# A change to a kernel

A Trainium2 kernel in raw Bass. Each change is traced through the code before it is run; then its result is given, and at the end why.

## The inputs

The reference program's inputs, by name, type and shape:

~~~text
L0_attn_hidden_states: float32 [2, 512, 256]
L0_attn_Wq: float32 [256, 256]
L0_attn_Wk: float32 [256, 256]
L0_attn_Wv: float32 [256, 256]
L0_attn_Wb: float32 [256, 16]
L0_attn_bb: float32 [16]
L0_attn_Wo: float32 [256, 256]
L0_ffn_gate_w: float32 [64, 256]
L0_ffn_w_gate: float32 [64, 96, 256]
L0_ffn_w_up: float32 [64, 96, 256]
L0_ffn_w_down: float32 [64, 256, 96]
L1_attn_Wq: float32 [256, 256]
L1_attn_bq: float32 [256]
L1_attn_Wk: float32 [256, 256]
L1_attn_bk: float32 [256]
L1_attn_Wv: float32 [256, 256]
L1_attn_bv: float32 [256]
L1_attn_Wo: float32 [256, 256]
L1_attn_bo: float32 [256]
L1_ffn_gate_w: float32 [8, 256]
L1_ffn_w1: float32 [8, 512, 256]
L1_ffn_w2: float32 [8, 256, 512]
L1_ffn_w3: float32 [8, 512, 256]
~~~

## The kernel

This version passes the check below. Parts that the changes do not touch are left out, as marked.

~~~python
from contextlib import ExitStack
import numpy as np
import concourse.bass as bass
from concourse import mybir
ALU = mybir.AluOpType
ACT = mybir.ActivationFunctionType
F32 = mybir.dt.float32
BF16 = mybir.dt.bfloat16
U32 = mybir.dt.uint32
I32 = mybir.dt.int32
AX = mybir.AxisListType
P = 128
N, D = 1024, 256
NT = N // P
KT = D // P
T = 512
H, HD = 16, 16
# ... lines 18 to 27 left out
SCALE = HD ** -0.5
EPS = 1e-5
E0, F0, K0 = 64, 96, 8
# ... lines 31 to 39 left out
def build_kernel(nc, a, out):
    with ExitStack() as ctx:
        def sb(name, shape, dt=F32):
            return ctx.enter_context(nc.sbuf_tensor(name, shape, dt))
        def sem(name):
            return ctx.enter_context(nc.semaphore(name))
        scores = ctx.enter_context(nc.psum_tensor("scores", [P, 2, 3 * 512], F32))
        misc = ctx.enter_context(nc.psum_tensor("misc", [P, 2, 512], F32))
        X = sb("X", [P, NT, D])
        xnT = sb("xnT", [P, KT, N])
# ... lines 50 to 56 left out
        identf = cf[:, 0:128]
# ... lines 58 to 60 left out
        onesf = cf[:, 1160:1161]
# ... lines 62 to 69 left out
        s_var, s_std, s_xn = sem("variance"), sem("std"), sem("xn_tile")
        s_tr, s_xnT = sem("transposed"), sem("xnT_quarter")
# ... lines 72 to 91 left out
            def link(ins):
                count[0] += 1
                ins.then_inc(s, 1)
                eng.wait_ge(s, count[0])
            return link
        def dve_norm(dve, link, n, xn, tiles=range(NT)):
            lo, hi = tiles.start, tiles.stop
            for t in tiles:
                ins = nc.vector.bn_stats(stats[:, t, :], X[:, t, :])
            link(ins)
            for t in tiles:
                ins = nc.vector.bn_aggr(mv[:, t, :], stats[:, t, :])
            ins.then_inc(s_var, 1)
            dve.wait_ge(s_std, n + 1)
            link(nc.vector.reciprocal(rstd[:, lo:hi], std[:, lo:hi]))
            for t in tiles:
                nc.vector.tensor_scalar(xn[:, t, :], X[:, t, :], mv[:, t, 0:1], rstd[:, t:t + 1],
                                        ALU.subtract, ALU.mult).then_inc(s_xn, 1)
        def act_std(act, n, tiles=range(NT)):
            lo, hi = tiles.start, tiles.stop
            act.wait_ge(s_var, n + 1)
            nc.scalar.activation(std[:, lo:hi], mv[:, lo:hi, 1], ACT.Sqrt, bias=eps[:, 0:1]).then_inc(s_std, 1)
        def pe_transposes(pe, n, src, ready, pairs=range(NT // 2)):
            for p in pairs:
                ready(p)
                if 4 * n + p - 1 > 0:
                    pe.wait_ge(s_xnT, 4 * n + p - 1)
                for k in range(KT):
                    for t in range(2):
                        c = (2 * k + t) * P
                        ins = nc.tensor.transpose(misc[:, p % 2, c:c + P],
                                                  src[:, 2 * p + t, k * P:(k + 1) * P], identf)
                ins.then_inc(s_tr, 1)
        def act_transposes(act, n, pairs=range(NT // 2)):
            for p in pairs:
                act.wait_ge(s_tr, 4 * n + p + 1)
                nc.scalar.copy(xnT[:, :, 2 * P * p:2 * P * (p + 1)],
                               misc[:, p % 2, :].rearrange("p (k n) -> p k n", k=KT)).then_inc(s_xnT, 1)
        def xn_ready(pe, l):
            return lambda p: pe.wait_ge(s_xn, NT * l + 2 * p + 2)
        with ExitStack() as att:
            def sba(name, shape, dt=F32):
                return att.enter_context(nc.sbuf_tensor(name, shape, dt))
# ... lines 135 to 222 left out
            with nc.Block() as block:
                @block.tensor
                def _(pe):
                    pe.wait_ge(s_w, 16 * 8)
                    pe_transposes(pe, 0, AO, xn_ready(pe, 0))
                    pe.wait_ge(s_xnT, 4)
                    def project(w):
                        c, (hg, b) = w % 2, unit(w // 2)
                        if w >= 3:
                            pe.wait_ge(s_rf, w)
                        for rot in range(2):
                            to = scores[:, w, rot * 512:rot * 512 + T] if w < 2 else misc[:, rot, :]
                            for k in range(KT):
                                ins = nc.tensor.matmul(to, wqk[:, 2 * c + rot, k, hg * P:(hg + 1) * P],
                                                       xnT[:, k, b * T:(b + 1) * T],
                                                       start=(k == 0), stop=(k == KT - 1))
                        ins.then_inc(s_pj, 1)
# ... lines 240 to 305 left out
                    def turn_g(u):
                        pe.wait_ge(s_ng, u + 1)
                        nc.tensor.transpose(scores[0:GH * NI, 1, 1024:1024 + P], ng[:], identf).then_inc(s_gt, 1)
# ... lines 309 to 326 left out
                    def join(u, q):
# ... lines 328 to 332 left out
                        for h in range(GH):
                            x = h * NI + it
                            if li == 1:
                                ins = nc.tensor.matmul(misc[0:64, 1, 64 * h:64 * h + 64], T1[64:128, q % 2, h, :],
                                                       XT[64:128, x, 64:128], start=True, stop=True)
                                continue
                            for lo, hi in PAIRS:
                                if lo.start == 0:
                                    nc.tensor.matmul(misc[hi, 1, 32 * h:32 * h + 32], turned[hi, :, x],
                                                     T1[hi, q % 2, h, 0:32], start=True, stop=True, skip_group_check=True,
                                                     tile_position=(hi.start, hi.start))
                                ins = nc.tensor.matmul(misc[lo, 1, 32 * h:32 * h + 32], T1[hi, q % 2, h, 0:32],
# ... lines 345 to 347 left out
                    def solve(u):
                        last = u + 1 == UNITS
                        for it in range(NI):
                            if it:
                                pe.wait_ge(s_uv, 4 * u + it)
                                for hh in range(2):
                                    for jt in range(it):
                                        for g in range(4):
                                            h = 4 * hh + g
                                            ins = nc.tensor.matmul(misc[32 * g:32 * g + 32, 0, hh * P:(hh + 1) * P],
# ... lines 358 to 364 left out
                                for hh in range(2):
                                    ins = nc.tensor.transpose(misc[:, 0, hh * P:(hh + 1) * P],
                                                              bankT[:, hh * P:(hh + 1) * P], identf)
                                ins.then_inc(s_st1, 1)
                            pe.wait_ge(s_r, 4 * u + it + 1)
                            for hh in range(2):
                                for g in range(4):
                                    h = 4 * hh + g
                                    ins = nc.tensor.matmul(misc[32 * g:32 * g + 32, 1, hh * P:(hh + 1) * P],
# ... lines 374 to 382 left out
                            for hh in range(2):
                                ins = nc.tensor.transpose(misc[:, 1, hh * P:(hh + 1) * P],
                                                          bankT[:, 256 + hh * P:256 + (hh + 1) * P], identf)
                            ins.then_inc(s_ut, 1)
                    def attend(u, hh):
                        pe.wait_ge(s_fa, use(1, u) + 4 * (hh + 1))
                        for jt in range(NI):
                            for g in range(4):
                                h, o = 4 * hh + g, OFF[jt]
                                ins = nc.tensor.matmul(misc[32 * g:32 * g + 32, hh, jt * P:T], U[:, jt, h, :],
                                                       Eu(u)[:, h, o:o + T - jt * P], start=(jt == 0),
                                                       stop=(jt == NI - 1), skip_group_check=True)
                        ins.then_inc(s_o, 1)
                    def turn_outputs(u, hh):
                        pe.wait_ge(s_oc, 2 * u + hh + 1)
                        for it in range(NI):
                            ins = nc.tensor.transpose(misc[:, hh, it * P:(it + 1) * P], bankT[:, it * P:(it + 1) * P], identf)
# ... lines 400 to 410 left out
                    project(2)
                    pe.wait_ge(s_mr, 2)
                    key_scores(0, [0, 1])
                    project(3)
                    key_scores(0, [2, 3, 4])
                    project(4)
                    key_scores(0, [5, 6, 7])
                    project(5)
                    project(6)
                    denominators(0)
                    project(7)
# ... lines 422 to 471 left out
                    pe_transposes(pe, 1, AO, lambda p: pe.wait_ge(s_ao, 2 * UNITS))
                    pe.wait_ge(s_xnT, 8)
                    pe.wait_ge(s_wol, 16)
                    for t in range(NT):
                        if t >= 2:
                            pe.wait_ge(s_xw, t - 1)
                        for k in range(KT):
                            ins = nc.tensor.matmul(misc[:, t % 2, 0:D], xnT[:, k, t * P:(t + 1) * P],
# ... lines 480 to 482 left out
                def _(dve):
# ... lines 484 to 487 left out
                    dve_norm(dve, link, 0, AO)
# ... lines 489 to 491 left out
                    def rotate_and_split(w):
                        dve.wait_ge(s_pj, w + 1)
                        a0, a1 = ropes[:, 0, :], ropes[:, 1, :]
                        straight, swapped = (scores[:, w, 0:T], scores[:, w, 512:512 + T]) if w < 2 else (misc[:, 0, :], misc[:, 1, :])
                        nc.vector.tensor_tensor(a0, straight, cosT, ALU.mult)
                        ins = nc.vector.tensor_tensor(a1, swapped, sinT, ALU.mult)
                        link(ins)
                        nc.vector.sem_inc(s_rf, 1)
                        link(nc.vector.tensor_tensor(a0, a0, a1, ALU.add))
# ... lines 501 to 510 left out
                    link(nc.vector.tensor_tensor(bcol, bcol, bb[:].unsqueeze(1).to_broadcast([P, NT, H]), ALU.add))
                    def maxima(u, m, slot):
                        c, h = m // 8, m % 8
                        dve.wait_ge(s_sa, 16 * u + m + 1)
                        nc.vector.tensor_reduce(bm[:, c, h, :],
                                                scores[:, slot, 0:WIDE].rearrange("p (a n) -> p a n", n=P),
                                                AX.X, ALU.max).then_inc(s_fd, 1)
# ... lines 518 to 520 left out
                        for it in range(NI):
                            first = ROWAT[it] // P
                            ins = nc.vector.tensor_reduce(
                                nm[:, c, :].rearrange("p (h i) -> p h i", i=NI)[:, :, it],
                                bm[:, c, :, first:first + it + 1], AX.X, ALU.max, negate=True)
# ... lines 526 to 549 left out
                    def scale(u):
# ... lines 551 to 557 left out
                        link(nc.vector.scalar_tensor_tensor(
                            out=ng[:].rearrange("p (h i) -> p h i", i=NI),
                            in0=den[:].rearrange("p (h i) -> p h i", i=NI), scalar=-1.0, in1=beta,
                            op0=ALU.mult, op1=ALU.mult))
# ... lines 562 to 569 left out
                    def invert(u):
                        link(nc.vector.tensor_tensor(
                            LB[:], LB[:], G[:].unsqueeze(1).to_broadcast([P, SB, SB]), ALU.mult))
                        Yc = Y[:].rearrange("p (c two) i -> p two c i", two=2)
                        done = {0: inverted[0], 1: inverted[0]}
                        for k in range(SB - 1):
# ... lines 576 to 578 left out
                            for x, n in parities:
# ... lines 580 to 582 left out
                                nc.vector.tensor_tensor(
                                    part, Yc[:, x, 0:n, k:k + 1].to_broadcast([P, n, w]),
                                    LB[:, k:k + 1, k + 1:SB].to_broadcast([P, n, w]), ALU.mult).then_inc(s_inv, 1)
                                inverted[0] += 1
                                products[x] = part, inverted[0]
                            for x, n in parities:
# ... lines 589 to 591 left out
                                nc.vector.tensor_tensor(below, below, part, ALU.add).then_inc(s_inv, 1)
# ... lines 593 to 599 left out
                    def scaled_sums(u, q):
# ... lines 601 to 605 left out
                        g_ = ng[:].rearrange("p (h i) -> p h i", i=NI)[:, :, it].unsqueeze(2)
                        for hi in (slice(64, 128),) if li else (PAIRS[0][1], PAIRS[1][1]):
                            ins = nc.vector.tensor_tensor(
                                T1[hi, q % 2, :, 0:n], misc[hi, 0, 0:GH * n].rearrange("p (h n) -> p h n", h=GH),
                                g_[hi].to_broadcast([hi.stop - hi.start, GH, n]), ALU.mult)
                        ins.then_inc(s_t1, 1)
                    def solved(u):
                        hg, b = unit(u)
                        for it in range(NI):
                            v = VB[:, b * NI + it, hg * P:(hg + 1) * P].rearrange("p (h d) -> p h d", d=HD)
                            g_ = ng[:].rearrange("p (h i) -> p h i", i=NI)[:, :, it].unsqueeze(2).to_broadcast([P, GH, HD])
                            r = R[:, :, 0:HD]
                            if it:
                                dve.wait_ge(s_s, 3 * u + it)
                                nc.vector.tensor_copy(bankT[:, 0:256], misc[:, 0, 0:256]).then_inc(s_sn, 1)
                                dve.wait_ge(s_st1, 3 * u + it)
                                link(nc.vector.tensor_tensor(
                                    r, misc[:, 0, 0:2 * P].rearrange("p (h d) -> p h d", d=32)[:, :, 0:HD], g_, ALU.mult))
                                nc.vector.tensor_tensor(r, r, v, ALU.add).then_inc(s_r, 1)
# ... lines 625 to 627 left out
                            nc.vector.tensor_copy(bankT[:, 256:512], misc[:, 1, 0:256]).then_inc(s_un, 1)
# ... lines 629 to 631 left out
                            nc.vector.tensor_copy(U[:, it, :, 0:HD],
                                                  misc[:, 1, 0:2 * P].rearrange("p (h d) -> p h d", d=32)[:, :, 0:HD]
                                                  ).then_inc(s_uv, 1)
                    def outputs(u):
                        hg, b = unit(u)
                        for hh in range(2):
                            dve.wait_ge(s_ot, 2 * u + hh + 1)
                            o4 = misc[:, hh, :].rearrange("p (i g d) -> p i g d", i=NI, g=4)
# ... lines 640 to 643 left out
                            nc.vector.tensor_tensor(
                                AO[:, b * NI:(b + 1) * NI, c:c + 4 * HD].rearrange("p i (g d) -> p i g d", g=4),
                                o4[:, :, :, 0:HD], rec[:].unsqueeze(3).to_broadcast([P, NI, 4, HD]),
                                ALU.mult).then_inc(s_ao, 1)
# ... lines 648 to 671 left out
                    for t in range(NT):
                        dve.wait_ge(s_wo, t + 1)
                        nc.vector.tensor_tensor(X[:, t, :], misc[:, t % 2, 0:D], X[:, t, :], ALU.add).then_inc(s_xw, 1)
                    dve.wait_ge(s_xw, NT)
                @block.scalar
                def _(act):
                    act.wait_ge(s_eps, 1)
                    act_std(act, 0)
                    act_transposes(act, 0)
                    for t in range(NT):
                        act.wait_ge(s_v, t + 1)
                        nc.scalar.copy(VB[:, t, :], misc[:, t % 2, 0:D + H]).then_inc(s_vc, 1)
                    def rows(u, c):
# ... lines 685 to 687 left out
                        nc.scalar.copy(mrow[:, c, :], scores[0:96, c, WIDE:WIDE + 64].bitcast(BF16)).then_inc(s_mr, 1)
                    def exps(u, c, h):
                        k = use(c, u) + h
                        act.wait_ge(s_sc, k + 1)
                        nc.scalar.activation(Eu(u)[:, h, :], scores[:, k % 2, 0:WIDE], ACT.Exp,
                                             scale=SCALE).then_inc(s_fa, 1)
                    def key_softmax(u):
# ... lines 695 to 699 left out
                        for s in range(2):
                            for it in range(NI):
                                to, of = diagonal_block(u, s, it)
                                nc.scalar.copy(to, of).then_inc(s_ga, 1)
                        act.wait_ge(s_den, u + 1)
                        nc.scalar.copy(bankD[:], scores[:, 1, 0:512]).then_inc(s_dc, 1)
                    def fill_XT(u, s):
                        rows = slice(SB * s, SB * (s + 1))
                        nc.scalar.copy(XT[rows, :, rows], turned[rows].rearrange("p i e -> p e i")).then_inc(s_xt, 1)
                    def joined(u, q):
# ... lines 710 to 713 left out
                        if li == 1:
                            ins = nc.scalar.copy(xt[0:64, :, 64:128],
                                                 misc[0:64, 1, :].rearrange("p (h n) -> p h n", h=GH))
                        else:
                            nc.scalar.copy(xr[32:64, :, 0:32],
                                           misc[32:64, 1, 0:256].rearrange("p (h n) -> p h n", h=GH))
                            for lo, hi in PAIRS:
                                ins = nc.scalar.copy(xt[lo, :, hi],
                                                     misc[lo, 1, 0:256].rearrange("p (h n) -> p h n", h=GH))
                        ins.then_inc(s_lv, 1)
                    def copy_outputs(u, hh):
# ... lines 725 to 727 left out
                        nc.scalar.copy(bankT[:], misc[:, hh, :]).then_inc(s_oc, 1)
# ... lines 729 to 760 left out
                    act_transposes(act, 1)
                @block.gpsimd
                def _(pool):
# ... lines 764 to 771 left out
                    pool.wait_ge(s_xn, NT)
# ... lines 773 to 795 left out
                def _(sp):
                    sp.dma_start(X[:], a["x"].rearrange("(t p) d -> p t d", p=P)).then_inc(s_x, 16)
# ... lines 798 to 843 left out
                    sp.dma_start(X[:], a["x"].rearrange("(t p) d -> p t d", p=P)).then_inc(s_x, 16)
        w13 = sb("w13", [P, E1, KT, 2 * F1])
        w2 = sb("w2", [P, E1, FT, D])
        w1 = sb("w_lin", [P, 4, KT, D])
        bias = sb("bias_lin", [P, 3, KT])
        bo = sb("bo", [P, D])
        s_lw = sem("lin_weights")
        ig = sb("gather_slots", [P, NT, K0], U32)
        w8 = sb("w8", [P, NT, K0])
        NG = 16
        s_gb = [sem(f"rows_moved{j}") for j in range(NG)]
        s_acc0 = sem("row_added")
        gb = sb("gb", [P, NG, D])
        def levels(j):
            return NT if j < K0 else 0
        def gather_at(g):
            return (g % NT, g // NT) if g < NG else ((g - NG) // (K0 - 2), 2 + (g - NG) % (K0 - 2))
        with ExitStack() as moe:
            def sbm(name, shape, dt=F32):
                return moe.enter_context(nc.sbuf_tensor(name, shape, dt))
            xn = sbm("xn_moe", [P, NT, D])
# ... lines 865 to 874 left out
            m8 = sbm("m8", [P, NT, K0])
            V8g = sbm("V8g", [P, NT, K0])
            V8s = sbm("V8s", [P, NT, K0])
            isc = sbm("scatter_slots", [P, NT, K0], U32)
# ... lines 879 to 885 left out
            yb = xnT[:].rearrange("p k n -> p (k n)").rearrange("p (y t d) -> p y t d", y=NY, t=2)
# ... lines 887 to 900 left out
            with nc.Block() as block:
                @block.tensor
                def _(pe):
                    pe_transposes(pe, 2, xn, xn_ready(pe, 1))
                    pe.wait_ge(s_xnT, 12)
                    pe.wait_ge(s_gw, 16)
                    for t in range(NT):
                        for k in range(KT):
                            ins = nc.tensor.matmul(scores[:, 0, t * E0:(t + 1) * E0], xnT[:, k, t * P:(t + 1) * P],
# ... lines 910 to 918 left out
                    def turn(j, i):
                        pe.wait_ge(s_lx[j], (i + 1) * 16)
                        for k in range(KT):
                            for t in range(2):
                                c = (2 * k + t) * P
                                ins = nc.tensor.transpose(misc[:, j % 2, c:c + P], xg[:, j, t, k * P:(k + 1) * P], identf)
                        ins.then_inc(s_t, 1)
# ... lines 926 to 932 left out
                    def turn_hidden(j, e):
                        pe.wait_ge(s_h, e + 1)
                        for t in range(2):
                            ins = nc.tensor.transpose(scores[0:F0, j % 2, 512 + t * P:512 + (t + 1) * P],
                                                      hid[:, j % 2, t, :], identf)
# ... lines 938 to 947 left out
                    def body(i, first, last):
                        for j in range(NB):
                            e = NB * i + j
                            if not (last and j == NB - 1):
                                turn((j + 1) % NB, i + (j + 1) // NB)
# ... lines 953 to 960 left out
                    turn(0, 0)
# ... lines 962 to 966 left out
                def _(dve):
                    link = chain(dve, s_dv2)
                    dve_norm(dve, link, 1, xn)
# ... lines 970 to 972 left out
                    link(nc.vector.tensor_reduce(mx[:], lg, AX.X, ALU.max))
                    nc.vector.tensor_tensor(pr[:], lg, mx[:].unsqueeze(2).to_broadcast(bc), ALU.subtract).then_inc(s_sub, 1)
                    dve.wait_ge(s_ex, 1)
                    link(nc.vector.tensor_reduce(mx[:], pr[:], AX.X, ALU.add))
                    link(nc.vector.reciprocal(mx[:], mx[:]))
                    link(nc.vector.tensor_tensor(pr[:], pr[:], mx[:].unsqueeze(2).to_broadcast(bc), ALU.mult))
# ... lines 979 to 988 left out
                    link(nc.vector.tensor_scalar(slot[:], rk, float(CAP), -1.0, ALU.min, ALU.add))
                    link(nc.vector.tensor_scalar(val[:], rk, float(CAP), None, ALU.is_le))
                    link(nc.vector.tensor_tensor(slot[:], slot[:], base0.unsqueeze(1).to_broadcast(bc), ALU.add))
                    link(nc.vector.tensor_scalar(slot[:], slot[:], -1.0, BIG, ALU.mult, ALU.add))
                    link(nc.vector.tensor_tensor(Vg[:], slot[:], selb[:], ALU.mult))
                    link(nc.vector.tensor_tensor(Vs[:], Vg[:], val[:], ALU.mult))
# ... lines 995 to 998 left out
                    nc.vector.tensor_scalar(isc[:], V8s[:], -1.0, BIG, ALU.mult, ALU.add).then_inc(s_idx, 1)
                    nc.vector.tensor_scalar(ig[:], V8g[:], -1.0, BIG, ALU.mult, ALU.add).then_inc(s_idx, 1)
                    link(nc.vector.tensor_tensor(pr[:], pr[:], val[:], ALU.mult))
                    for g in range(NT * K0):
                        t, k = g // K0, g % K0
                        if g >= 2:
                            dve.wait_ge(s_pk, g - 1)
                        nc.vector.scalar_tensor_tensor(
                            out=pick[:, g % 2, :], in0=Vg[:, t, :], scalar=V8g[:, t, k:k + 1], in1=pr[:, t, :],
                            op0=ALU.is_equal, op1=ALU.mult, accum_out=w8[:, t, k:k + 1]).then_inc(s_pk, 1)
                    dve.wait_ge(s_pk, NT * K0)
# ... lines 1010 to 1016 left out
                    def body(i, first, last):
                        for j in range(NB):
# ... lines 1019 to 1021 left out
                            nc.vector.tensor_tensor(hid[:, j % 2], sg[:, j % 2], up, ALU.mult).then_inc(s_h, 1)
# ... lines 1023 to 1031 left out
                def _(act):
                    act_std(act, 1)
                    act_transposes(act, 2)
                    act.wait_ge(s_sub, 1)
                    nc.scalar.activation(pr[:], pr[:], ACT.Exp).then_inc(s_ex, 1)
                    for i, name in enumerate(("wk1", "wv1", "wq1", "wo1")):
                        act.dma_start(w1[:, i], a[name].rearrange("(k p) n -> p k n", p=P)).then_inc(s_lw, 16)
                    for i, name in enumerate(("bk1", "bv1", "bq1")):
                        act.dma_start(bias[:, i, :], a[name].rearrange("(k p) -> p k", p=P),
                                     allow_slow_non_contiguous=True).then_inc(s_lw, 16)
                    act.dma_start(bo[:], a["bo1"].partition_broadcast(P)).then_inc(s_lw, 16)
# ... lines 1043 to 1045 left out
                    def copy_hidden(j, e):
                        act.wait_ge(s_th0, e + 1)
                        nc.scalar.copy(hT[:, j % 2, :], scores[0:F0, j % 2, 512:512 + CAP]).then_inc(s_hc0, 1)
                    def copy_rows(j, e):
                        act.wait_ge(s_t, e + 1)
                        nc.scalar.copy(xgT[:, j % 2].rearrange("p k n -> p (k n)"), misc[:, j % 2, :]).then_inc(s_xt0, 1)
# ... lines 1052 to 1065 left out
                def _(pool):
                    pool.wait_ge(s_idx, 2)
                    pool.wait_ge(s_zf, 16 * NZ)
                    for k in range(K0):
                        for t in range(NT):
                            pool.indirect_dma_start(
                                out=xbuf, out_offset=bass.IndirectOffsetOnAxis(ap=isc[:, t, k:k + 1], axis=0),
                                in_=xn[:, t, :], in_offset=None, bounds_check=E0 * CAP - 1,
                                oob_is_err=False).then_inc(s_gb[k], 16)
                    for j in range(NY):
                        pool.wait_ge(s_st[j], 16 * ((E0 - K0) // NY + (j == 0)))
                    for g in range(NG):
                        t, k = gather_at(g)
                        if g == NT:
                            pool.wait_ge(s_st[1], 16 * ((E0 - K0) // NY + 1))
                        rows = (E0 - K0 + 1 + k) * CAP
# ... lines 1082 to 1086 left out
                def _(sp):
# ... lines 1088 to 1091 left out
                    def load_rows(j, e):
                        if isinstance(e, int) and e < K0:
# ... lines 1094 to 1113 left out
                                load_weights((j // GE + NW - 2) % NW, NW * i + j // GE + NW - 2)
                            if not (first and j < 2):
                                store((j - 2) % NB, e - 2)
                    steps(sp.Fori, E0 // NB, body)
                    store(NB - 2, E0 - 2)
                    store(NB - 1, E0 - 1)
                    for j in range(NY):
                        sp.wait_ge(s_st[j], 16 * (E0 // NY))
        with ExitStack() as lin:
# ... lines 1123 to 1132 stand in the diff
                sem("lin_projected"), sem("lin_low"), sem("lin_phi"), sem("lin_context"),
                sem("lin_out"), sem("lin_added"), sem("lin_chain"))
            with nc.Block() as block:
                @block.gpsimd
                def _(pool):
                    for g in range(NG, NT * K0):
                        t, k = gather_at(g)
                        pool.wait_ge(s_acc0, g - NG + 1)
                        pool.indirect_dma_start(
                            out=gb[:, g % NG, :], out_offset=None, in_=ybuf,
                            in_offset=bass.IndirectOffsetOnAxis(ap=ig[:, t, k:k + 1], axis=0),
                            bounds_check=E0 * CAP - 1, oob_is_err=True).then_inc(s_gb[g % NG], 16)
# ... lines 1145 to 1187 stand in the diff
                    def add_gathered(g):
                        t, k = gather_at(g)
                        dve.wait_ge(s_gb[g % NG], 16 * (g // NG + 1 + levels(g % NG)))
                        if k:
# ... lines 1192 to 1242 stand in the diff
                return ffn.enter_context(nc.sbuf_tensor(name, shape, dt))
            xn = sbf("xn_ffn", [P, NT, D])
            gate1 = sbf("gate1", [P, KT, E1])
            bc = [P, NT, E1]
            pr = sbf("probs1", bc)
            mx = sbf("mx1", [P, NT])
            m8 = sbf("m81", bc)
            i8 = sbf("i81", bc, U32)
            f8 = sbf("f81", bc)
# ... lines 1252 to 1282 left out
            assert K1 * NT == NG
# ... lines 1284 to 1293 left out
            with nc.Block() as block:
                @block.sync
                def _(sp):
# ... lines 1297 to 1312 left out
                        body(t, t % 2)
                    with sp.Fori(2, TL // 2 - 1) as i:
                        body(2 * i, 0)
                        body(2 * i + 1, 1)
                    for t in range(TL - 3, TL):
                        body(t, t % 2)
                    store(TL - 1, (TL - 1) % 2)
                    sp.wait_ge(s_acc, NT * K1)
                    sp.dma_start(out.rearrange("(t p) d -> p t d", p=P), X[:]).then_inc(s_out, 16)
# ... lines 1322 to 1329 stand in the diff
                            ins = nc.tensor.matmul(misc[:, 0, t * E1:(t + 1) * E1], xnT[:, k, t * P:(t + 1) * P],
                                                   gate1[:, k, :], start=(k == 0), stop=(k == KT - 1))
                    ins.then_inc(s_lg, 1)
                    pe.wait_ge(s_sel, 1)
                    for q in range(NT):
                        nc.tensor.matmul(scores[:, 0, T:T + E1], onesb, selb[:, q, :], start=(q == 0), stop=(q == NT - 1))
                    for t in range(NT):
                        for q in range(t + 1):
# ... lines 1338 to 1343 left out
                    def turn_x(t, j):
# ... lines 1345 to 1350 left out
                        for k in range(KT):
                            ins = nc.tensor.transpose(misc[:, 1, k * P:(k + 1) * P], xg[:, j, k * P:(k + 1) * P], identf)
                        ins.then_inc(s_xt, 1)
                    def project(t, j, e, g, s):
                        for k in range(KT):
                            ins = nc.tensor.matmul(scores[:, j, g * F1:(g + 1) * F1], xgT[:, j, k, :],
                                                   w13[:, bass.ds(e, 1), k, g * F1:(g + 1) * F1].rearrange("p e n -> p (e n)"),
                                                   start=(k == 0), stop=(k == KT - 1))
                        ins.then_inc(s, 1)
                    def turn_h(t, j):
# ... lines 1361 to 1363 left out
                        for f in range(FT):
                            ins = nc.tensor.transpose(scores[:, j, 2 * F1 + f * P:2 * F1 + (f + 1) * P],
                                                      hid[:, j, f * P:(f + 1) * P], identf)
                        ins.then_inc(s_th, 1)
                    def down(t, j, e):
# ... lines 1369 to 1371 left out
                        for f in range(FT):
                            ins = nc.tensor.matmul(misc[:, 0, 0:D], hT[:, j, f * P:(f + 1) * P],
# ... lines 1374 to 1378 left out
                    def body(t, j):
# ... lines 1380 to 1385 left out
                        project(t, j, e, 0, s_g)
                        if not (isinstance(t, int) and t == 0):
                            turn_h(t - 1, 1 - j)
                        project(t, j, e, 1, s_u)
                        if not (isinstance(t, int) and t == 0):
                            down(t - 1, 1 - j, expert(t - 1))
                    turn_x(0, 0)
                    pairs_of_tiles(pe.Fori, body)
                    turn_h(TL - 1, (TL - 1) % 2)
# ... lines 1395 to 1402 stand in the diff
                        act.wait_ge(s_xt, t + 1)
                        if not (isinstance(t, int) and t < 2):
                            act.wait_ge(s_u, t - 1)
                        nc.scalar.copy(xgT[:, j].rearrange("p k n -> p (k n)"), misc[:, 1, 0:KT * P]).then_inc(s_xc, 1)
                    def body(t, j):
                        if not (isinstance(t, int) and t + 1 == TL):
                            copy_x(t + 1, 1 - j)
                        act.wait_ge(s_g, t + 1)
                        if not (isinstance(t, int) and t < 2):
                            act.wait_ge(s_h, t - 1)
                        nc.scalar.activation(sg[:, j, :], scores[:, j, 0:F1], ACT.Silu).then_inc(s_sl, 1)
                    copy_x(0, 0)
                    pairs_of_tiles(act.Fori, body)
# ... lines 1416 to 1422 stand in the diff
                    nc.vector.tensor_tensor(pr[:], lg, mx[:].unsqueeze(2).to_broadcast(bc), ALU.subtract).then_inc(s_sub, 1)
                    dve.wait_ge(s_ex, 1)
                    link(nc.vector.tensor_reduce(mx[:], pr[:], AX.X, ALU.add))
                    link(nc.vector.reciprocal(mx[:], mx[:]))
                    link(nc.vector.tensor_tensor(pr[:], pr[:], mx[:].unsqueeze(2).to_broadcast(bc), ALU.mult))
                    for t in range(NT):
                        ins = nc.vector.max(m8[:, t, :], pr[:, t, :])
                    link(ins)
# ... lines 1431 to 1434 left out
                    for k in range(K1):
                        ins = nc.vector.tensor_tensor(one[:, k], iota8.unsqueeze(1).to_broadcast(bc),
                                                      f8[:, :, k].unsqueeze(2).to_broadcast(bc), ALU.is_equal)
                    link(ins)
                    nc.vector.tensor_tensor(selb[:], one[:, 0], one[:, 1], ALU.add).then_inc(s_sel, 1)
                    link(nc.vector.tensor_tensor(den2[:], m8[:, :, 0], m8[:, :, 1], ALU.add))
                    link(nc.vector.reciprocal(den2[:], den2[:]))
                    link(nc.vector.tensor_tensor(wt[:], m8[:, :, 0:K1], den2[:].unsqueeze(2).to_broadcast([P, NT, K1]), ALU.mult))
# ... lines 1443 to 1445 left out
                    link(nc.vector.tensor_scalar(cnt[:], scores[:, 0, T:T + E1], float(CAP // P), None, ALU.mult))
                    link(nc.vector.tensor_tensor(over[:], cnt[:].unsqueeze(2).to_broadcast(sq),
                                                 steps_of.unsqueeze(1).to_broadcast(sq), ALU.is_gt))
                    link(nc.vector.tensor_reduce(tiles[:], over[:], AX.X, ALU.add))
                    link(nc.vector.tensor_tensor_scan(ends[:], onesf.to_broadcast([P, E1]), tiles[:], 0.0, ALU.mult, ALU.add))
                    link(nc.vector.tensor_tensor(first_slot[:], ends[:], tiles[:], ALU.subtract))
                    link(nc.vector.tensor_scalar(first_slot[:], first_slot[:], float(P), -1.0, ALU.mult, ALU.add))
                    rk = scores[:, 0, 0:NT * E1].rearrange("p (t e) -> p t e", e=E1)
                    link(nc.vector.tensor_tensor(pos[:], rk, first_slot[:].unsqueeze(1).to_broadcast(bc), ALU.add))
                    for k in range(K1):
                        ins = nc.vector.tensor_tensor(at_k[:, k], pos[:], one[:, k], ALU.mult)
                    link(ins)
                    link(nc.vector.tensor_reduce(slot_f[:], at_k[:], AX.X, ALU.add))
                    nc.vector.tensor_copy(slots[:], slot_f[:]).then_inc(s_sl1, 1)
                    link(nc.vector.tensor_scalar(cnt[:], ends[:], float(CAP), None, ALU.mult))
                    tq = [1, TL, E1]
                    link(nc.vector.tensor_tensor(past[:], base0[0:1, 0:TL].unsqueeze(2).to_broadcast(tq),
                                                 cnt[0:1, :].unsqueeze(1).to_broadcast(tq), ALU.is_ge))
                    link(nc.vector.tensor_reduce(owner_f[:], past[:], AX.X, ALU.add))
# ... lines 1465 to 1468 left out
                    def copy_y(t, j):
# ... lines 1470 to 1472 left out
                        nc.vector.tensor_copy(yb[:, j, :], misc[:, 0, 0:D]).then_inc(s_yc, 1)
                    def body(t, j):
# ... lines 1475 to 1478 left out
                        nc.vector.tensor_tensor(hid[:, j, :], sg[:, j, :], scores[:, j, F1:2 * F1], ALU.mult).then_inc(s_h, 1)
# ... lines 1480 to 1484 left out
                    for k in range(K1):
                        for t in range(NT):
                            dve.wait_ge(s_gb[k * NT + t], 16 * (NT * K0 // NG + 1 + levels(k * NT + t)))
                            if k:
                                dve.wait_ge(s_acc, t + 1)
                            nc.vector.scalar_tensor_tensor(out=X[:, t, :], in0=gb[:, k * NT + t, :], scalar=wt[:, t, k:k + 1],
                                                           in1=X[:, t, :], op0=ALU.mult, op1=ALU.add).then_inc(s_acc, 1)
                @block.gpsimd
                def _(pool):
                    pool.wait_ge(s_sl1, 1)
                    pool.wait_ge(s_zf1, 16 * NZ1)
                    for k in range(K1):
                        for t in range(NT):
                            pool.indirect_dma_start(
                                out=xs, out_offset=bass.IndirectOffsetOnAxis(ap=slots[:, k, t:t + 1], axis=0),
                                in_=xn[:, t, :], in_offset=None, bounds_check=TL * P - 1,
# ... lines 1501 to 1509 left out
def shape_constants():
    r = np.arange(P)
    half = HD // 2
    inv = (np.float32(1.0) / np.power(np.float32(10000.0), np.arange(half, dtype=np.float32) / np.float32(half))).astype(np.float32)
    ang = (np.arange(T, dtype=np.float32)[:, None] * inv[None, :]).astype(np.float32)
    cos, sin = np.cos(ang).astype(np.float32), np.sin(ang).astype(np.float32)
    d = r % HD
    C = cos[:, d % half].T
    S = np.where(d[:, None] < half, -1.0, 1.0) * sin[:, d % half].T
# ... lines 1519 to 1525 left out
    first = strict.copy()
# ... lines 1527 to 1529 left out
def kernel(**inputs):
# ... lines 1531 to 1536 left out
    data = {
# ... lines 1538 to 1540 left out
        "bb": g["L0_attn_bb"], "gate0": g["L0_ffn_gate_w"].T,
# ... lines 1542 to 1544 left out
        "wk1": g["L1_attn_Wk"].T, "wv1": g["L1_attn_Wv"].T, "wq1": g["L1_attn_Wq"].T, "wo1": g["L1_attn_Wo"].T,
        "bk1": g["L1_attn_bk"], "bv1": g["L1_attn_bv"], "bq1": g["L1_attn_bq"], "bo1": g["L1_attn_bo"],
        "gate1": g["L1_ffn_gate_w"].T,
# ... lines 1548 to 1560 left out
    return r.results[0]["out_0"].reshape(2, T, D)
~~~

## The check

Each version is built for the chip and then run in the instruction-level simulator with its race detector on. The run must end, and the outputs must be finite and agree with the reference within bounds. A version can fail by a data race, a semaphore race, a deadlock, NaN or inf, wrong values, a read of memory that it has not written, or a refusal by the build. The simulator fills memory that was never written with NaN and refuses most reads of bytes that still belong to an earlier tile.

## Change 1, to the kernel above

~~~diff
--- before.py
+++ after.py
@@ -1123,10 +1123,10 @@
             def sbl(name, shape, dt=F32):
                 return lin.enter_context(nc.sbuf_tensor(name, shape, dt))
             xn = sbl("xn_lin", [P, NT, D])
-            low = sbl("low", [P, 2, 2, T])
-            relu = sbl("relu", [P, 2, 2, T])
-            kv = sbl("kv", [P, 2, T])
-            cum = sbl("cum", [P, 2, T])
+            low = sbl("low", [P, 2, 2, D])
+            relu = sbl("relu", [P, 2, 2, D])
+            kv = sbl("kv", [P, 2, KT, P])
+            cum = sbl("cum", [P, 2, KT, P])
             ctxT = sbl("ctxT", [P, KT, N])
             s_re = sem("lin_relu")
             s_pr, s_lo, s_ph, s_cx, s_oo, s_xl, s_kvr = (
@@ -1145,43 +1145,46 @@
                 @block.tensor
                 def _(pe):
                     pe.wait_ge(s_lw, 16 * 8)
-                    for half in range(2):
-                        pe_transposes(pe, 3, xn, xn_ready(pe, 2), range(2 * half, 2 * half + 2))
-                        pe.wait_ge(s_xnT, 14 + 2 * half)
-                        for mt in range(KT):
-                            w = 2 * half + mt
-                            if w >= 2:
-                                pe.wait_ge(s_cx, w - 1)
-                            for c in range(3):
+                    def turn(t):
+                        pe.wait_ge(s_xn, NT * 2 + t + 1)
+                        if t:
+                            pe.wait_ge(s_xnT, 12 + t)
+                        for k in range(KT):
+                            ins = nc.tensor.transpose(misc[:, 0, k * P:(k + 1) * P], xn[:, t, k * P:(k + 1) * P], identf)
+                        ins.then_inc(s_tr, 1)
+                    def project(t):
+                        pe.wait_ge(s_xnT, 12 + t + 1)
+                        if t >= 2:
+                            pe.wait_ge(s_cx, t - 1)
+                        for c in (2, 0, 1):
+                            for mt in range(KT):
+                                b = (c * KT + mt) * P
                                 for k in range(KT):
-                                    ins = nc.tensor.matmul(scores[:, w % 2, c * T:(c + 1) * T],
-                                                           w1[:, c, k, mt * P:(mt + 1) * P],
-                                                           xnT[:, k, half * T:(half + 1) * T],
-                                                           start=(k == 0), stop=(k == KT - 1))
-                            ins.then_inc(s_pr, 1)
-                    for half in range(2):
-                        pe.wait_ge(s_cx, 2 * half + 2)
-                        for t in range(HT * half, HT * (half + 1)):
-                            if t >= 2:
-                                pe.wait_ge(s_xl, t - 1)
-                            for k in range(KT):
-                                ins = nc.tensor.matmul(misc[:, t % 2, 0:D], ctxT[:, k, t * P:(t + 1) * P], w1[:, 3, k, :],
-                                                       start=(k == 0), stop=(k == KT - 1))
-                            ins.then_inc(s_oo, 1)
+                                    ins = nc.tensor.matmul(scores[:, t % 2, b:b + P], w1[:, c, k, mt * P:(mt + 1) * P],
+                                                           xnT[:, k, t * P:(t + 1) * P], start=(k == 0), stop=(k == KT - 1))
+                        ins.then_inc(s_pr, 1)
+                    def out(t):
+                        pe.wait_ge(s_cx, t + 1)
+                        if t:
+                            pe.wait_ge(s_xl, t)
+                        for k in range(KT):
+                            ins = nc.tensor.matmul(misc[:, 1, 0:D], ctxT[:, k, t * P:(t + 1) * P], w1[:, 3, k, :],
+                                                   start=(k == 0), stop=(k == KT - 1))
+                        ins.then_inc(s_oo, 1)
+                    for t in range(NT):
+                        turn(t)
+                        project(t)
+                        out(t)
                 @block.scalar
                 def _(act):
-                    for half in range(2):
-                        act_std(act, 2 + half, range(HT * half, HT * (half + 1)))
-                        act_transposes(act, 3, range(2 * half, 2 * half + 2))
-                        for mt in range(KT):
-                            w, r = 2 * half + mt, mt
-                            act.wait_ge(s_pr, w + 1)
-                            for x, c in ((0, 0), (1, 2)):
-                                ins = nc.scalar.activation(relu[:, r, x, :], scores[:, r, c * T:(c + 1) * T], ACT.Relu,
-                                                           bias=bias[:, c, mt:mt + 1])
-                            ins.then_inc(s_re, 1)
-                            act.wait_ge(s_lo, w + 1)
-                            nc.scalar.activation(low[:, r], low[:, r], ACT.Exp).then_inc(s_ph, 1)
+                    for t in range(NT):
+                        r = t % 2
+                        act_std(act, 2 + t, range(t, t + 1))
+                        act.wait_ge(s_tr, 12 + t + 1)
+                        nc.scalar.copy(xnT[:, :, t * P:(t + 1) * P],
+                                       misc[:, 0, 0:KT * P].rearrange("p (k n) -> p k n", k=KT)).then_inc(s_xnT, 1)
+                        act.wait_ge(s_lo, t + 1)
+                        nc.scalar.activation(low[:, r], low[:, r], ACT.Exp).then_inc(s_ph, 1)
                 @block.vector
                 def _(dve):
                     link = chain(dve, s_kvr)
@@ -1192,51 +1195,66 @@
                             dve.wait_ge(s_acc0, g if k > 1 else g - NT + 1)
                         nc.vector.scalar_tensor_tensor(out=X[:, t, :], in0=gb[:, g % NG, :], scalar=w8[:, t, k:k + 1],
                                                        in1=X[:, t, :], op0=ALU.mult, op1=ALU.add).then_inc(s_acc0, 1)
-                    def gathered(t):
-                        for k in range(2, K0):
-                            add_gathered(NG + t * (K0 - 2) + k - 2)
-                    def window(half, mt):
-                        w, r = 2 * half + mt, mt
-                        dve.wait_ge(s_re, w + 1)
+                    def of_tile(t):
+                        return range(NG + t * (K0 - 2), NG + (t + 1) * (K0 - 2))
+                    def lowered(t):
+                        r = t % 2
+                        dve.wait_ge(s_pr, t + 1)
                         for x, c in ((0, 0), (1, 2)):
-                            ins = nc.vector.tensor_scalar(low[:, r, x, :], scores[:, r, c * T:(c + 1) * T],
-                                                          bias[:, c, mt:mt + 1], 0.0, ALU.add, ALU.min)
+                            for mt in range(KT):
+                                b = (c * KT + mt) * P
+                                ins = nc.vector.tensor_scalar(low[:, r, x, mt * P:(mt + 1) * P], scores[:, r, b:b + P],
+                                                              bias[:, c, mt:mt + 1], 0.0, ALU.add, ALU.min)
                         ins.then_inc(s_lo, 1)
-                        dve.wait_ge(s_ph, w + 1)
+                        for x, c in ((0, 0), (1, 2)):
+                            for mt in range(KT):
+                                b = (c * KT + mt) * P
+                                ins = nc.vector.tensor_scalar(relu[:, r, x, mt * P:(mt + 1) * P], scores[:, r, b:b + P],
+                                                              bias[:, c, mt:mt + 1], 0.0, ALU.add, ALU.max)
+                        ins.then_inc(s_re, 1)
+                    def context(t):
+                        r = t % 2
+                        dve.wait_ge(s_re, t + 1)
+                        dve.wait_ge(s_ph, t + 1)
                         link(nc.vector.tensor_tensor(relu[:, r], relu[:, r], low[:, r], ALU.add))
-                        link(nc.vector.scalar_tensor_tensor(out=kv[:, r, :], in0=scores[:, r, T:2 * T],
-                                                            scalar=bias[:, 1, mt:mt + 1], in1=relu[:, r, 0, :],
-                                                            op0=ALU.add, op1=ALU.mult))
-                        link(nc.vector.tensor_tensor_scan(cum[:, r, :], onesf.to_broadcast([P, T]), kv[:, r, :],
-                                                          0.0, ALU.mult, ALU.add))
-                        nc.vector.scalar_tensor_tensor(out=ctxT[:, mt, half * T:(half + 1) * T], in0=cum[:, r, :],
-                                                       scalar=SCALE, in1=relu[:, r, 1, :], op0=ALU.mult,
-                                                       op1=ALU.mult).then_inc(s_cx, 1)
-                    def add_outputs(half):
-                        x = X[:, HT * half:HT * (half + 1), :]
-                        link(nc.vector.tensor_tensor(x, x, bo[:].unsqueeze(1).to_broadcast([P, HT, D]), ALU.add))
-                        for t in range(HT * half, HT * (half + 1)):
-                            dve.wait_ge(s_oo, t + 1)
-                            nc.vector.tensor_tensor(X[:, t, :], misc[:, t % 2, 0:D], X[:, t, :], ALU.add).then_inc(s_xl, 1)
+                        for mt in range(KT):
+                            b = (KT + mt) * P
+                            ins = nc.vector.scalar_tensor_tensor(out=kv[:, r, mt, :], in0=scores[:, r, b:b + P],
+                                                                 scalar=bias[:, 1, mt:mt + 1],
+                                                                 in1=relu[:, r, 0, mt * P:(mt + 1) * P],
+                                                                 op0=ALU.add, op1=ALU.mult)
+                        link(ins)
+                        for mt in range(KT):
+                            ins = nc.vector.tensor_tensor_scan(cum[:, r, mt, :], onesf.to_broadcast([P, P]), kv[:, r, mt, :],
+                                                               cum[:, 1 - r, mt, P - 1:P] if t % HT else 0.0,
+                                                               ALU.mult, ALU.add)
+                        link(ins)
+                        nc.vector.scalar_tensor_tensor(out=ctxT[:, :, t * P:(t + 1) * P], in0=cum[:, r],
+                                                       scalar=SCALE, in1=relu[:, r, 1, :].rearrange("p (m n) -> p m n", m=KT),
+                                                       op0=ALU.mult, op1=ALU.mult).then_inc(s_cx, 1)
+                    def add_output(t):
+                        dve.wait_ge(s_oo, t + 1)
+                        nc.vector.tensor_tensor(X[:, t, :], misc[:, 1, 0:D], X[:, t, :], ALU.add).then_inc(s_xl, 1)
                     for g in range(NG):
                         add_gathered(g)
-                    for t in range(HT):
-                        gathered(t)
-                    dve.wait_ge(s_acc0, NG + HT * (K0 - 2))
+                    for g in of_tile(0):
+                        add_gathered(g)
                     dve.wait_ge(s_lw, 16 * 8)
-                    dve_norm(dve, link, 2, xn, range(HT))
-                    gathered(HT)
-                    gathered(HT + 1)
-                    window(0, 0)
-                    gathered(HT + 2)
-                    window(0, 1)
-                    gathered(HT + 3)
-                    dve.wait_ge(s_acc0, NT * K0)
-                    dve_norm(dve, link, 3, xn, range(HT, NT))
-                    window(1, 0)
-                    window(1, 1)
-                    add_outputs(0)
-                    add_outputs(1)
+                    for t in range(NT):
+                        dve.wait_ge(s_acc0, NG + (t + 1) * (K0 - 2))
+                        dve_norm(dve, link, 2 + t, xn, range(t, t + 1))
+                        dve.wait_ge(s_xn, NT * 2 + t + 1)
+                        link(nc.vector.tensor_tensor(X[:, t, :], X[:, t, :], bo[:], ALU.add))
+                        ahead = of_tile(t + 1) if t + 1 < NT else ()
+                        for g in ahead[:2]:
+                            add_gathered(g)
+                        lowered(t)
+                        for g in ahead[2:-3]:
+                            add_gathered(g)
+                        context(t)
+                        for g in ahead[-3:]:
+                            add_gathered(g)
+                        add_output(t)
                     dve.wait_ge(s_xl, NT)
         with ExitStack() as ffn:
             def sbf(name, shape, dt=F32):
@@ -1322,8 +1340,8 @@
                     sp.wait_ge(s_out, 16)
                 @block.tensor
                 def _(pe):
-                    pe_transposes(pe, 4, xn, xn_ready(pe, 3))
-                    pe.wait_ge(s_xnT, 20)
+                    pe_transposes(pe, 5, xn, xn_ready(pe, 3))
+                    pe.wait_ge(s_xnT, 24)
                     pe.wait_ge(s_gw, 16)
                     for t in range(NT):
                         for k in range(KT):
@@ -1395,8 +1413,8 @@
                     down(TL - 1, (TL - 1) % 2, expert(TL - 1))
                 @block.scalar
                 def _(act):
-                    act_std(act, 4)
-                    act_transposes(act, 4)
+                    act_std(act, 10)
+                    act_transposes(act, 5)
                     act.wait_ge(s_sub, 1)
                     nc.scalar.activation(pr[:], pr[:], ACT.Exp).then_inc(s_ex, 1)
                     def copy_x(t, j):
@@ -1416,7 +1434,7 @@
                 @block.vector
                 def _(dve):
                     link = chain(dve, s_lnk)
-                    dve_norm(dve, link, 4, xn)
+                    dve_norm(dve, link, 10, xn)
                     dve.wait_ge(s_lg, 1)
                     lg = misc[:, 0, 0:NT * E1].rearrange("p (t e) -> p t e", e=E1)
                     link(nc.vector.tensor_reduce(mx[:], lg, AX.X, ALU.max))
~~~

### Trace

1. Hunks in order.
   - Buffers: `low` and `relu` go from [P,2,2,512] to [P,2,2,256]; `kv` and `cum` become [P,2,KT,P].
   - PE: `turn`, `project` and `out` per tile t=0..7, using `misc` banks 0 and 1 and `scores` slot t%2; s_xn, s_xnT, s_tr, s_cx, s_pr, s_xl, s_oo.
   - ACT: per-tile std, xnT copy and Exp; the Relu is gone from ACT.
   - DVE: `lowered`, `context`, `add_output` and a new gather order; s_lo, s_re, s_ph, s_cx, s_xl, s_acc0.
   - Last block: transposes n 4 to 5, `s_xnT` 20 to 24, norm index 4 to 10.

2. Buffers. `low` falls from 8 KiB to 4 KiB per partition, `relu` likewise, and `kv` and `cum` each fall from 4 KiB to 2 KiB. Space shrinks, so no sum is needed.

3. Counters entering the block. Transposes n=0,1,2 leave s_tr and s_xnT at 12. Norms 0 and 1 leave s_var and s_std at 2 and s_xn at 16. t=0: `pe.wait_ge(s_xn, NT * 2 + t + 1)` is 17, ACT waits s_tr 13, and `project` waits s_xnT 13. t=3: 20, 16, 16. t=7: 24, 20, 20. Afterwards s_tr and s_xnT are 20. With n=5, p=0 waits s_xnT 19 and ACT waits s_tr 21; the end is 24, which is `pe.wait_ge(s_xnT, 24)`. Norms 2..9 bring s_var to 10, so `act_std(act, 10)` waits 11, the eleventh. s_xn is 24, and `xn_ready(pe, 3)` begins at 26. All agree.

4. Can `turn` overwrite `misc` bank 0 under the ACT copy? `turn(1)` waits s_xnT 13, which copy 0 raises; `turn(7)` waits 19, raised by copy 6. ACT reads only bank 0 and `out` writes only bank 1, so the two do not meet in a bank. Bank 1: `out(t)` waits `s_xl` t, raised when `add_output(t-1)` has read it. While DVE reads bank 1 for t, PE can reach only the first wait of `turn(t+1)`, on s_xn. The banks stay apart.

5. `scores`. The offset `b = (c * KT + mt) * P` runs 0..640 with width 128: c=0 takes 0..255 and c=1 takes 256..511 in the slot's first bank, c=2 takes 512..767 in the second. No output crosses a bank. Do several starts in one bank destroy sums? k is innermost, so each two-matmul group ends before the next start, and the Trainium skill's PSUM page says a start clears bits and not data. The finished neighbours survive.
   Slot reuse: `project(2)` waits s_cx 1, so the final DVE op of `context(0)` has finished, and the slot's reads precede it in DVE's FIFO (the kv ones are linked). `project(7)` waits 6, meaning context 5. While DVE reads slot r for t, PE has passed s_pr t+1 and sits in `out(t)` at s_cx t+1. It cannot touch the slot.

6. Does the order of engines deadlock? For t=0, DVE norm raises s_var 3, ACT std raises s_std 3, and DVE writes xn. PE turns, ACT copies, PE projects, and DVE runs `lowered`. ACT Exp raises s_ph 1, `context` raises s_cx 1, PE runs `out`, and `add_output` raises s_xl 1. Then DVE norms tile 1 while ACT is already at s_var 4. t=7 has the same chain with an empty `ahead`. No engine waits on something queued behind itself.

7. Gathers. Six per tile: `ahead[:2]`, `ahead[2:-3]` (one) and `ahead[-3:]` (three) cover all six in order. For t=0 the list is 22..27, and `of_tile(0)` is 16..21. `dve.wait_ge(s_acc0, NG + (t + 1) * (K0 - 2))` is 22 at t=0, with 22 adds issued, and 64 at t=7. For k>1 each add waits s_acc0 = g, matching the unchanged ascending order. GpSimd refills slot g%16 after g-15 adds and depends on nothing else here. It moves on freely.

8. `low` and `relu`. `lowered` issues four `low` ops, with s_lo on the last; does ACT see the first three complete? The skill's advanced page and PSUM page give the Vector queue as strict FIFO, and the vector page says the next op does not start until the pipe empties, so the last op's increment follows the earlier ones. The next four ops write `relu`, not `low`, so ACT's in-place Exp is undisturbed. `context` waits s_re t+1 and s_ph t+1 before adding. Reuse at t=2: `low[:, 0]` was read in context 0 by a linked op. `relu[:, 0]` was read last by the unlinked `ctxT` op of context 0; `lowered(2)` waits s_pr 3, and `project(2)` waited s_cx 1. The chain orders it.

9. The scan carry. t=0 starts at 0.0. t=1 reads `cum[:, 0, mt, 127:128]`, t=3 reads slot 0 written by t=2, t=4 restarts at 0.0 and t=7 reads slot 0 from t=6. The unseen HT must be 4, since the old `HT * half` with eight tiles of 128 halves at T=512; the restart is then the batch border. Is the carry stale when read? The vector page warns that a pointer scalar read straight after its writer without a semaphore is stale. Here the scans of t-1 were closed by `link(ins)`, whose wait covers the last, and the mt=0 scan precedes it in FIFO. Is a [P,1] start legal? The same page speaks of a `tensor_tensor_scan` with a pointer scalar, and all its SBUF inputs start at partition 0, so no quadrants differ.
   Overwrite: scan t writes slot r, last read by scan t-1 as carry (linked) and by `ctxT` of t-2 (s_cx through s_pr). That is ordered too.

10. Shapes and arithmetic. `kv[:, r, mt, :]` is 128 wide, with v at `(KT + mt) * P`, that is c=1 and bias column 1. `ctxT[:, :, t*P:(t+1)*P]`, `cum[:, r]` and the rearranged query half are all [P,2,128]. The max/add op gives the same Relu of x+bias that ACT gave. Each two-source Vector op takes at most one tensor from PSUM, as the skill requires. `out` as a function name stays local to `_(pe)`, so the later `out.rearrange` in the sync stream still sees the argument.

11. X. `dve.wait_ge(s_xn, NT * 2 + t + 1)` follows the norm, so adding `bo` cannot reach X[:, t] under its read; it also leaves xn without `bo`. The add is linked before `add_output`. `bo`, `bias` and `w1` are covered by both `s_lw` 128 waits. Gathers for t+1 touch another tile. After the loop, `s_xl` 8 holds the block's end. `xnT`, once aliased as `yb`, has its stores awaited by `sp.wait_ge(s_st[j], ...)` in the earlier block.

12. Forecast. No fault was found. The riskiest new access is the carry read `cum[:, 1 - r, mt, P - 1:P]`, closed by the previous tile's `link(ins)` and by the s_cx to s_pr chain for reuse. Waits on these counters in left-out lines cannot be checked. A pass is expected.

Verdict before the run: it passes the check (chance of passing: 88 in 100).

### Result

The version passed the check.

## Why change 1 passed

A near version failed with a data race:

~~~text
PsumBankConflict: PSUM bank conflict (core 0): Activation READ(scores) and the earlier DVE READ(scores) both use PSUM bank 0, partitions 0-31, and nothing orders them: the earlier instruction is DVE instruction #1230 and engine Activation is only synchronized with DVE instructions through #1225.
[cut]
~~~

From that version to this one:

~~~diff
--- before.py
+++ after.py
@@ -1184,13 +1184,4 @@
                         nc.scalar.copy(xnT[:, :, t * P:(t + 1) * P],
                                        misc[:, 0, 0:KT * P].rearrange("p (k n) -> p k n", k=KT)).then_inc(s_xnT, 1)
-                        act.wait_ge(s_pr, t + 1)
-                        if t >= 2:
-                            act.wait_ge(s_cx, t - 1)
-                        for x, c in ((0, 0), (1, 2)):
-                            for mt in range(KT):
-                                b = (c * KT + mt) * P
-                                ins = nc.scalar.activation(relu[:, r, x, mt * P:(mt + 1) * P], scores[:, r, b:b + P], ACT.Relu,
-                                                           bias=bias[:, c, mt:mt + 1])
-                        ins.then_inc(s_re, 1)
                         act.wait_ge(s_lo, t + 1)
                         nc.scalar.activation(low[:, r], low[:, r], ACT.Exp).then_inc(s_ph, 1)
@@ -1216,4 +1207,10 @@
                                                               bias[:, c, mt:mt + 1], 0.0, ALU.add, ALU.min)
                         ins.then_inc(s_lo, 1)
+                        for x, c in ((0, 0), (1, 2)):
+                            for mt in range(KT):
+                                b = (c * KT + mt) * P
+                                ins = nc.vector.tensor_scalar(relu[:, r, x, mt * P:(mt + 1) * P], scores[:, r, b:b + P],
+                                                              bias[:, c, mt:mt + 1], 0.0, ALU.add, ALU.max)
+                        ins.then_inc(s_re, 1)
                     def context(t):
                         r = t % 2
~~~

The likeliest break is two engines reading one PSUM bank at once. In the kernel before the change, ACT's Relu and DVE's `low` both read `scores`. DVE's `dve.wait_ge(s_re, w + 1)` put ACT's read first.

The change drops that order: `lowered` starts at `dve.wait_ge(s_pr, t + 1)`. It is safe because ACT no longer reads `scores` in this block. Both `ALU.min` and `ALU.max` run on DVE, and ACT's Exp works on `low` in SBUF.

The near version kept the Relu on ACT behind `act.wait_ge(s_pr, t + 1)` and, from t=2, `act.wait_ge(s_cx, t - 1)`. Its `lowered` has the same s_pr wait, since that line is outside the diff. One PE increment therefore released both readers of slot t%2. The message gives an Activation read and the earlier DVE instruction #1230 on bank 0, with Activation synchronized only through #1225. It does not name the lines; the DVE one is likely a `low` read, because the `kv` read waits for s_re and s_ph.

The deciding rule is in the message and in the Trainium skill's PSUM page: two engines on one bank and quadrant need an order, reads against reads included. For the remaining `misc` traffic, ACT reads bank 0 and DVE bank 1.

The trace in hindsight. Steps 1, 4 and 5 hold the pieces: "the Relu is gone from ACT", the `misc` banks kept apart, and `scores` checked between PE and DVE. No step asks whether ACT and DVE may read `scores` together, so the main risk closes only by implication. Step 12 ranks the carry read highest instead.

Step 8 is false in "the next op does not start until the pipe empties": the vector page adds "A next op that is not held starts earlier". Its strict FIFO point remains on the PSUM page's word: step 8 also credits the advanced page, which gives queue depths and does not say FIFO.

The recounted semaphore values, offsets and slots agree with the code. Step 9's HT = 4 is inferred from the old loop, since its definition is left out; the pass supports it in the simulator. The pass also settles there the carry's legality and the counters, but nothing about the chip.

To carry over. When a change replaces a wait between two engines that read the same PSUM bank, check whether both still read it and which line orders them, since read against read also conflicts; moving both reads to one engine removes the pair.
